# A change to a kernel

A Trainium2 kernel in raw Bass. Each change is traced through the code before it is run; then its result is given, and at the end why.

## The inputs

The reference program's inputs, by name, type and shape:

~~~text
x: float32 [8, 512, 256]
ctx_1024: float32 [8, 512, 256]
mask_BxSxS2_if1: int32 [8, 512, 512]
L0_ffn_gate_w: float32 [8, 256]
L0_ffn_gate_up_proj: float32 [8, 2048, 256]
L0_ffn_down_proj: float32 [8, 256, 1024]
L1_xattn_Wq: float32 [256, 256]
L1_xattn_bq: float32 [256]
L1_xattn_Wk: float32 [256, 256]
L1_xattn_bk: float32 [256]
L1_xattn_Wv: float32 [256, 256]
L1_xattn_bv: float32 [256]
L1_xattn_Wo: float32 [256, 256]
L1_xattn_bo: float32 [256]
L1_ffn_Wq: float32 [256, 512]
L1_ffn_Wkv: float32 [256, 1024]
L1_ffn_Ws: float32 [256, 8]
L1_ffn_Wo: float32 [8, 64, 256]
L1_ffn_bo: float32 [8, 256]
~~~

## The kernel

This version passes the check below. Parts that the changes do not touch are left out, as marked.

~~~python
from contextlib import ExitStack
import concourse.bass as bass
from concourse import mybir
ALU = mybir.AluOpType
ACT = mybir.ActivationFunctionType
AX = mybir.AxisListType
F32 = mybir.dt.float32
BF16 = mybir.dt.bfloat16
F32R = mybir.dt.float32r
I32 = mybir.dt.int32
U32 = mybir.dt.uint32
P = 128
B, S, D = 8, 512, 256
KC = D // P
TB = S // P
NT = B * TB
E, F = 8, 1024
FC = F // P
TOPK = 2
XT = 2 * P
# ... lines 21 to 26 stand in the diff
MASKED = -2.0 ** 32
class Names:
    def __init__(self, nc, ctx, tag):
        self.nc, self.ctx, self.tag, self.sems = nc, ctx, tag, []
    def sb(self, name, shape, dt=F32):
        return self.ctx.enter_context(self.nc.sbuf_tensor(f"{self.tag}_{name}", shape, dt))
    def ps(self, name, shape, dt=F32):
        return self.ctx.enter_context(self.nc.psum_tensor(f"{self.tag}_{name}", shape, dt))
    def sem(self, name):
        self.sems.append(self.ctx.enter_context(self.nc.semaphore(f"{self.tag}_{name}")))
        return self.sems[-1]
def constants(nc, ident, before, ones, iota8):
    with ExitStack() as ctx:
        m = Names(nc, ctx, "const")
        filled, done = m.sem("filled"), m.sem("done")
        block = ctx.enter_context(nc.Block())
        @block.gpsimd
        def _(pool):
            pool.memset(ident[:, :], 0.0).then_inc(filled, 1)
            pool.memset(before[:, :], 0.0).then_inc(filled, 1)
            pool.memset(ones[:, :], 1.0).then_inc(done, 1)
            for e in range(E):
                pool.memset(iota8[:, e:e + 1], float(e)).then_inc(done, 1)
            pool.wait_ge(filled, 2)
            pool.affine_select(out=ident[:, :], in_=ident[:, :], compare_op=ALU.not_equal, fill=1.0,
                               base=0, pattern=[[-1, P]], channel_multiplier=1).then_inc(done, 1)
            pool.affine_select(out=before[:, :], in_=before[:, :], compare_op=ALU.is_ge, fill=1.0,
                               base=0, pattern=[[-1, P]], channel_multiplier=1).then_inc(done, 1)
            pool.wait_ge(done, E + 3)
    return m.sems
def rstd_steps(act, dve, *, var, std, rstd, eps, stats_ready, std_ready, rstd_ready):
    if act is not None:
        act.wait_ge(stats_ready, 1)
        act.activation(std, var, ACT.Sqrt, bias=eps).then_inc(std_ready, 1)
# ... lines 61 to 67 stand in the diff
        mv = m.sb("mv", [P, NT, 2])
        std = m.sb("std", [P, NT])
        rstd = m.sb("rstd", [P, NT])
        eps = m.sb("eps", [P, 1])
        ctxT = m.sb("ctxT", [P, KC, B * S])
        gq = m.sb("gq", [P, KC, B * S])
        xn = m.sb("xn", [P, TB, D])
        gk = m.sb("gk", [P, KC, S])
# ... lines 76 to 83 left out
        xnT = m.ps("xnT", [P, KC, S])
        att = [m.ps(f"att{i}", [P, TB, D]) for i in range(2)]
# ... lines 86 to 90 left out
        x_in_done = [m.sem(f"x_in{i}") for i in range(4)]
# ... lines 92 to 100 left out
        x_added, st2_done = m.sem("x_added"), m.sem("st2_done")
# ... lines 102 to 105 left out
        xv = x_in.rearrange("(t p) d -> p t d", p=P)
        @block.sync
        def _(sp):
            for i in range(4):
                sp.dma_start(x[:, i * TB * 2:(i + 1) * TB * 2, :], xv[:, i * TB * 2:(i + 1) * TB * 2, :]).then_inc(x_in_done[i], 16)
            sp.dma_start(ctxT[:, :, :], ctxT_in.rearrange("(c p) n -> p c n", p=P)).then_inc(ctx_in, 16)
            for w, name in ((wk, "wkT"), (wv, "wvT")):
                sp.dma_start(w[:, :, :], io[name].rearrange("(c p) n -> p c n", p=P)).then_inc(kv_w_in, 16)
            sp.dma_start(bk[:, :], io["bk"].rearrange("(c p) -> p c", p=P), allow_slow_non_contiguous=True).then_inc(kv_w_in, 16)
            for b in range(B):
                sp.wait_ge(kl_ready, b * KC + KC)
                sp.dma_start(k_d[b * 2 * D:(b + 1) * 2 * D, :].rearrange("(r c p) n -> p r c n", r=2, p=P),
                             kp[:, b % 2, :, :, :].bitcast(F32)).then_inc(k_put[b % 2], 16)
# ... lines 119 to 124 stand in the diff
        @block.gpsimd
        def _(pool):
            pool.memset(vst[:, :, :, :, :, :], 1.0).then_inc(ones_set, 1)
        @block.tensor
        def _(pe):
            def keys(b, c):
                if b:
                    pe.wait_ge(kl_ready, b * KC - KC + c + 1)
                for i in range(KC):
                    last = pe.matmul(kv[c][:, :], wk[:, i, c * P:(c + 1) * P], ctxT[:, i, b * S:(b + 1) * S], start=(i == 0), stop=(i == KC - 1))
# ... lines 135 to 165 left out
            for b in range(B):
                pe.wait_ge(at_ready, b * KC + (KC + 1))
                pe.wait_ge(x_added, b + 1)
# ... lines 169 to 176 left out
        def _(act):
# ... lines 178 to 186 left out
            act.activation(minus[:, :], ident[:, :], ACT.Copy, scale=-1.0).then_inc(minus_set, 1)
# ... lines 188 to 193 left out
            for b in range(B):
                act.wait_ge(k1_ready, b + 1)
                act.activation(gk[:, :, :], ctxT[:, :, b * S:(b + 1) * S], ACT.Gelu).then_inc(gk_ready, 1)
# ... lines 197 to 200 left out
                for r, full, ready in ((0, k_full, kh_ready), (1, kl_full, kl_ready)):
                    for c in range(KC):
                        act.wait_ge(full, b * KC + c + 1)
                        act.activation(kp[:, b % 2, r, c, :], kv[c][:, :], ACT.Identity, bias=bk[:, c:c + 1]).then_inc(ready, 1)
            act.wait_ge(mx_ready, B)
            for b in range(B):
                act.wait_ge(at_ready, b * KC + 1)
                for c in range(KC):
                    act.activation(ex[:, c, :], gq[:, c, b * S:(b + 1) * S], ACT.Exp,
                                   bias=negmax[:, b * KC + c:b * KC + c + 1], accum_out=esum[:, c:c + 1]).then_inc(ex_ready, 1)
# ... lines 211 to 215 left out
        def _(dve):
# ... lines 217 to 230 left out
            def normalise(tile):
                for i in range(TB):
                    t = tile + i
                    dve.tensor_scalar(xn[:, i, :], x[:, bass.ds(t, 1), :], mv[:, bass.ds(t, 1), 0],
                                      rstd[:, bass.ds(t, 1)], ALU.subtract, ALU.mult).then_inc(xn_ready, 1)
            normalise(0)
            with dve.Fori(0, B) as b:
# ... lines 238 to 240 left out
                dve.tensor_scalar(k1[:, :, :], gk[:, :, :], 1.0, None, ALU.add).then_inc(k1_ready, 1)
                dve.wait_ge(k1_ready, b + 2)
                dve.wait_ge(gq_ready, b + 2)
                for c in range(KC):
                    dve.scalar_tensor_tensor(out=junk[:, c, :], in0=gq[:, c, bass.ts(b, S)], scalar=1.0, in1=k1[:, c, :],
                                             op0=ALU.add, op1=ALU.mult, accum_out=qk[:, c, :]).then_inc(qk_ready, 1)
                dve.wait_ge(qk_ready, (b + 1) * KC)
                dve.tensor_scalar(qk[:, :, :], qk[:, :, :], 1.0 / D ** 0.5, None, ALU.mult).then_inc(qks_ready, 1)
                dve.wait_ge(qks_ready, b + 1)
                for c in range(KC):
                    dve.tensor_scalar(gq[:, c, bass.ts(b, S)], gq[:, c, bass.ts(b, S)], 1.0, qk[:, c, :],
                                      ALU.add, ALU.mult).then_inc(en_ready, 1)
# ... lines 253 to 257 left out
            for i in range(2):
                dve.memset(junk[:, 0, i:i + 1], 0.0).then_inc(x_added, 1)
            def attend(b, par):
# ... lines 261 to 263 left out
                for c in range(KC):
                    dve.scalar_tensor_tensor(out=at[:, par, c, :], in0=ex[:, c, :], scalar=rsum[:, c:c + 1],
                                             in1=ctxT[:, c, bass.ds(b * S, S)], op0=ALU.mult, op1=ALU.mult).then_inc(at_ready, 1)
            def add(b, par):
                dve.wait_ge(att_ready, b + 1)
                dve.tensor_tensor(x[:, bass.ds(b * TB, TB), :], att[par][:, :, :], x[:, bass.ds(b * TB, TB), :], ALU.add).then_inc(x_added, 1)
                dve.wait_ge(x_added, b + 3)
                for i in range(TB):
                    dve.bn_stats(stats[:, bass.ds(b * TB + i, 1), :], x[:, bass.ds(b * TB + i, 1), :]).then_inc(st2_done, 1)
# ... lines 273 to 278 left out
            add(B - 2, 0)
            add(B - 1, 1)
            dve.wait_ge(st2_done, NT)
    return m.sems
def load_expert(queue, io, e, raw, w_in):
    queue.dma_start(raw[0][:, :, :], io["gateupT"][e].rearrange("(c p) f -> p c f", p=P)).then_inc(w_in, 16)
    queue.dma_start(raw[1][:, :, :], io["downT"][e].rearrange("(c p) d -> p c d", p=P)).then_inc(w_in, 16)
def split_expert(pool, e, raw, parts, ones, w_in, loads, heads_done, w_ready):
    blocks = [(raw[0][:, c, i * 4 * P:(i + 1) * 4 * P], parts[0][e % 2][:, :, c, i * 4 * P:(i + 1) * 4 * P])
              for c in range(KC) for i in range(2 * F // (4 * P))]
    blocks += [(raw[1][:, 2 * i:2 * i + 2, :].rearrange("p a d -> p (a d)"),
                parts[1][e % 2][:, :, 2 * i:2 * i + 2, :].rearrange("p r a d -> p r (a d)")) for i in range(FC // 2)]
    pool.wait_ge(w_in, 32 * loads)
    for w, part in blocks:
        last = pool.tensor_tensor(part[:, 0, :].rearrange("p (t n) -> p t n", n=P), w.rearrange("p (t n) -> p t n", n=P),
                                  ones[:, :].rearrange("p (a n) -> p a n", a=1).to_broadcast([P, 4, P]), ALU.mult)
    last.then_inc(heads_done, 1)
    pool.wait_ge(heads_done, e + 1)
# ... lines 297 to 303 stand in the diff
        std, rstd, eps = m.sb("std", [P, NT]), m.sb("rstd", [P, NT]), m.sb("eps", [P, 1])
        zeros = m.sb("zeros", [P, 2 * D])
        gateT = m.sb("gateT", [P, KC, E])
        xt = m.sb("xt", [P, 2, KC, P])
        logit = m.sb("logit", [P, NT, E])
        top = m.sb("top", [P, NT, 8])
        topi = m.sb("topi", [P, NT, 8], U32)
        topf = m.sb("topf", [P, NT, 8])
        hot = m.sb("hot", [P, TOPK, NT, E])
        both = m.sb("both", [P, NT, E])
        held = m.sb("held", [P, NT // TB, E])
        cum = m.sb("cum", [P, NT // TB + 1, E])
        ecap = m.sb("ecap", [P, E])
        counts = m.sb("counts", [P, E])
        tiles_i = m.sb("tiles_i", [P, E], I32)
        tiles_f = m.sb("tiles_f", [P, E])
        start = m.sb("start", [P, E + 1])
        shift = m.sb("shift", [P, E])
        pad_at = m.sb("pad_at", [P, E], I32)
        pos = m.sb("pos", [P, NT, E])
# ... lines 324 to 335 stand in the diff
        xn_ready, xtp_ready, xt_ready, lg_ready, lg_out = (m.sem("xn_ready"), m.sem("xtp_ready"), m.sem("xt_ready"),
# ... lines 337 to 344 stand in the diff
                  for c in range(KC) for i in range(2 * F // (4 * P))]
        pieces += [(raw[1][:, 2 * i:2 * i + 2, :].rearrange("p a d -> p (a d)"),
                    parts[1][0][:, :, 2 * i:2 * i + 2, :].rearrange("p r a d -> p r (a d)")) for i in range(FC // 2)]
        NG = NT // TB
        @block.sync
        def _(sp):
            sp.dma_start(gateT[:, :, :], io["gateT"].rearrange("(c p) e -> p c e", p=P)).then_inc(gate_in, 16)
            load_expert(sp, io, 0, raw, w_in)
            sp.wait_ge(zero_set, 1)
            sp.dma_start(outs[NT * TOPK * P:MAXT * XT, :].rearrange("(p r) d -> p r d", p=P),
                         zeros[:, 0:D].rearrange("p (a d) -> p a d", a=1).to_broadcast([P, MAXT * XT // P - NT * TOPK, D])).then_inc(spare_zeroed, 16)
            sp.wait_ge(w_ready, 1)
            load_expert(sp, io, 1, raw, w_in)
            sp.wait_ge(pads_ready, 1)
            for e in range(E):
                at = sp.value_load(pad_at[0:1, e:e + 1], min_val=0, max_val=(E - 1) * CAP + NT * P)
                sp.dma_start(rows[bass.ds(at, XT), :].rearrange("(p r) d -> p (r d)", p=P), zeros[:, :]).then_inc(padded, 16)
# ... lines 362 to 364 left out
        def _(pe):
# ... lines 366 to 373 left out
            def ranks(g):
# ... lines 375 to 378 left out
                pe.matmul(out[:, :, :], before[:, :], both[:, g * TB:(g + 1) * TB, :], start=True, stop=False)
                for k in range(TB - 1):
                    pe.matmul(out[:, k + 1:TB, :], ones[:, :], both[:, g * TB + k:g * TB + k + 1, :].to_broadcast([P, TB - 1 - k, E]),
                              start=False, stop=False, skip_group_check=True)
                pe.wait_ge(cum_ready, g + 1)
                pe.matmul(out[:, :, :], ones[:, :], cum[:, g:g + 1, :].to_broadcast([P, TB, E]), start=False, stop=True).then_inc(rank_ready, 1)
            pe.wait_ge(gate_in, 16)
            for t in range(NT):
                pe.wait_ge(xn_ready, t + 1)
# ... lines 388 to 394 stand in the diff
                if t >= TB and t % TB == 2:
                    ranks(t // TB - 1)
# ... lines 397 to 403 stand in the diff
            rstd_steps(act, None, var=mv[:, :, 1], std=std[:, :], rstd=None, eps=eps[:, 0:1],
                       stats_ready=stats_ready, std_ready=std_ready, rstd_ready=None)
            for t in range(NT):
                act.wait_ge(xtp_ready, t + 1)
                if t >= 2:
                    act.wait_ge(lg_ready, t - 1)
                act.copy(xt[:, t % 2, :, :], xtp[t % 2][:, :, :]).then_inc(xt_ready, 1)
                if t >= 2 * TB and t % 2 == 0:
                    i = (t - 2 * TB) // 2
                    w, part = pieces[i]
                    if i == 0:
                        act.wait_ge(w_in, 32)
                    act.copy(part[:, 0, :], w).then_inc(piece_ready if i < len(pieces) - 1 else heads_done, 1)
            act.wait_ge(diff_ready, 1)
            act.activation(wtmp[:, 1, :], wtmp[:, 0, :], ACT.Exp).then_inc(exp_ready, 1)
# ... lines 419 to 431 stand in the diff
            def then(ins):
                n[0] += 1
                ins.then_inc(step, 1)
                dve.wait_ge(step, n[0])
# ... lines 436 to 443 stand in the diff
                dve.wait_ge(lg_ready, (g + 1) * TB)
                dve.tensor_copy(logit[:, ts, :], lg[g % 2][:, :, :]).then_inc(lg_out, 1)
                dve.wait_ge(lg_out, g + 1)
                for t in range(g * TB, (g + 1) * TB):
                    last = dve.max(top[:, t, :], logit[:, t, :])
                then(last)
                for t in range(g * TB, (g + 1) * TB):
                    last = dve.max_index(topi[:, t, :], top[:, t, :], logit[:, t, :])
                then(last)
                then(dve.tensor_copy(topf[:, ts, :], topi[:, ts, :]))
                for j in range(TOPK):
                    ins = dve.tensor_tensor(hot[:, j, ts, :], topf[:, ts, j:j + 1].to_broadcast([P, TB, E]), per_expert(iota8[:, :]), ALU.is_equal)
                then(ins)
                dve.tensor_tensor(both[:, ts, :], hot[:, 0, ts, :], hot[:, 1, ts, :], ALU.add).then_inc(both_ready, 1)
            def count(g):
                dve.wait_ge(both_ready, g + 1)
                then(dve.tensor_reduce(held[:, g, :], both[:, g * TB:(g + 1) * TB, :].rearrange("p t e -> p e t"), AX.X, ALU.add))
                dve.tensor_tensor(cum[:, g + 1, :], cum[:, g, :], held[:, g, :], ALU.add).then_inc(cum_ready, 1)
                dve.wait_ge(cum_ready, g + 2)
            def position(g):
                ts = slice(g * TB, (g + 1) * TB)
                dve.wait_ge(rank_ready, g + 1)
                dve.tensor_tensor(pos[:, ts, :], rank[g % 2][:, :, :], per_expert(ecap[:, :]), ALU.add).then_inc(rank_out, 1)
                dve.wait_ge(rank_out, g + 1)
                for j in range(TOPK):
                    ins = dve.tensor_tensor(picked[:, j, ts, :], hot[:, j, ts, :], pos[:, ts, :], ALU.mult)
                then(ins)
                then(dve.tensor_reduce(placef[:, :, ts], picked[:, :, ts, :], AX.X, ALU.add))
                dve.tensor_copy(target[:, :, ts], placef[:, :, ts]).then_inc(placed, 1)
            def low(i):
                dve.wait_ge(piece_ready if i < len(pieces) - 1 else heads_done, i + 1 if i < len(pieces) - 1 else 1)
# ... lines 475 to 477 left out
            for t in range(NT):
                last = dve.bn_aggr(mv[:, t, :], stats[:, t, :])
            last.then_inc(stats_ready, 1)
            then(dve.tensor_scalar(ecap[:, :], iota8[:, :], float(CAP), None, ALU.mult))
            dve.memset(cum[:, 0, :], 0.0).then_inc(cum_ready, 1)
            rstd_steps(None, dve, var=None, std=std[:, :], rstd=rstd[:, :], eps=None,
# ... lines 484 to 488 left out
            for g in range(NG):
                choose(g)
                count(g)
                if g + 2 < NG:
                    normalise(g + 2)
                position(g)
                if g >= 2:
                    low(2 * g - 4)
# ... lines 497 to 504 stand in the diff
            then(dve.tensor_copy(tiles_f[:, :], tiles_i[:, :]))
            then(dve.memset(start[:, 0:1], 0.0))
            for e in range(E):
                then(dve.tensor_tensor(start[:, e + 1:e + 2], start[:, e:e + 1], tiles_f[:, e:e + 1], ALU.add))
            dve.tensor_copy(tile_at[:, :], start[:, :])
# ... lines 510 to 515 stand in the diff
            then(ins)
            then(dve.tensor_reduce(moved[:, 0, :, :], picked[:, :, :, :], AX.X, ALU.add))
            then(dve.tensor_tensor(moved[:, 1, :, :], placef[:, :, :], moved[:, 0, :, :], ALU.subtract))
            then(dve.tensor_copy(place[:, :, :], moved[:, 1, :, :]))
            dve.tensor_tensor(wtmp[:, 0, :], top[:, :, 1], top[:, :, 0], ALU.subtract).then_inc(diff_ready, 1)
            dve.wait_ge(exp_ready, 1)
# ... lines 522 to 528 stand in the diff
        H = XT // P
        xin = m.sb("xin", [P, H, D])
        xp = m.sb("xp", [P, 2, KC, XT], F32R)
        sg = m.sb("sg", [P, 2, 2, XT])
        h = m.sb("h", [P, FC, XT])
        hp = m.sb("hp", [P, 2, FC, XT], F32R)
        y = m.sb("y", [P, H, D])
        xtp = m.ps("xtp", [P, KC, XT])
        gp = [m.ps(f"gp{i}", [P, 2, XT]) for i in range(2)]
        up = [m.ps(f"up{i}", [P, 2, XT]) for i in range(2)]
        yp = m.ps("yp", [P, H, D])
        mark = m.ps("mark", [P, P])
        raw_m, made = m.sb("raw_m", [P, 2, S], I32), m.sb("made", [P, 2, S], BF16)
        least, lowest = m.sb("least", [P, 2, S]), m.sb("lowest", [P, 1])
# ... lines 543 to 549 stand in the diff
        block = ctx.enter_context(nc.Block())
        Q = FC // 2
        PIECES = B * S // P
        def bound(eng, e):
            return eng.value_load(tile_at[0:1, e:e + 1], min_val=1 if e else 0, max_val=MAXT)
        @block.sync
# ... lines 556 to 575 stand in the diff
                for c in range(KC):
                    for i in range(H):
                        last = pe.transpose(xtp[:, c, i * P:(i + 1) * P], xin[:, i, c * P:(c + 1) * P], ident[:, :])
                last.then_inc(xtp_ready, 1)
            pe.transpose(xtp[:, 0, 0:P], ident[:, :], ident[:, :]).then_inc(xtp_ready, 1)
            pe.wait_ge(x_in, 16)
            turn()
            for e in range(E):
                pe.wait_ge(w_ready, e + 1)
                with pe.Fori(bound(pe, e), bound(pe, e + 1)) as g:
# ... lines 586 to 599 left out
                    pe.wait_ge(x_in, g * 16 + 32)
# ... lines 601 to 612 left out
                pe.transpose(mark[:, :], ident[:, :], ident[:, :]).then_inc(expert_done, 1)
            pe.wait_ge(flag_step, 1)
            pe.matmul(summed[:, :], ones[:, :], lowest[:, :], start=True, stop=True).then_inc(flag_step, 1)
        @block.scalar
        def _(act):
            def head():
                act.copy(xp[:, 0, :, :], xtp[:, :, :]).then_inc(xh_ready, 1)
            act.copy(y[:, 0, 0:P], ident[:, :]).then_inc(y_ready, 1)
            act.wait_ge(y_ready, 1)
            act.dma_start(outs[0:P, 0:P], y[:, 0, 0:P]).then_inc(stored, 16)
            act.wait_ge(made_ready, 1)
            act.dma_start(bias[0:2 * P, :].rearrange("(h p) n -> p h n", p=P), made[:, :, :]).then_inc(bias_stored, 16)
# ... lines 625 to 627 left out
            with act.Fori(0, tiles) as g:
                act.wait_ge(made_ready, g + 1)
                piece = (g % PIECES) * (2 * P)
                act.dma_start(raw_m[:, :, :], io["masks"][bass.ds(piece, 2 * P), :].rearrange("(h p) n -> p h n", p=P)).then_inc(raw_in, 16)
# ... lines 632 to 645 left out
                act.dma_start(outs[bass.ts(g, XT), :].rearrange("(h p) d -> p h d", p=P), y[:, :, :]).then_inc(stored, 16)
                act.wait_ge(made_ready, g + 2)
                act.dma_start(bias[bass.ds(piece, 2 * P), :].rearrange("(h p) n -> p h n", p=P), made[:, :, :]).then_inc(bias_stored, 16)
# ... lines 649 to 652 left out
        def _(dve):
            def tail(n):
                dve.wait_ge(xh_ready, n)
                dve.tensor_tensor(xp[:, 1, :, :], xtp[:, :, :], xp[:, 0, :, :].bitcast(F32), ALU.subtract).then_inc(xl_ready, 1)
# ... lines 657 to 663 left out
            with dve.Fori(0, bound(dve, E)) as g:
                for q in range(Q):
                    dve.wait_ge(u_ready, g * Q + (q + 1))
                    dve.wait_ge(s_ready, g * Q + (q + 1))
                    dve.tensor_tensor(h[:, 2 * q:2 * q + 2, :], up[q % 2][:, :, :], sg[:, q % 2, :, :], ALU.mult).then_inc(h_ready, 1)
# ... lines 669 to 675 left out
                dve.tensor_scalar(made[:, :, :], raw_m[:, :, :], 0.0, MASKED, ALU.is_equal, ALU.mult).then_inc(made_ready, 1)
# ... lines 677 to 680 left out
            dve.tensor_reduce(lowest[:, :], least[:, :, :], AX.XY, ALU.min).then_inc(flag_step, 1)
            dve.wait_ge(flag_step, 2)
            dve.tensor_scalar(flag[:, :], summed[:, :], 0.0, None, ALU.is_lt).then_inc(flag_step, 1)
def cross_attention(nc, io, outs, x, weight, place, ident, ones, bias, flag, q_d, k_d, v_d, weights, w_in, s_weights, s_wo):
    with ExitStack() as ctx:
        m = Names(nc, ctx, "ca")
        HALF, RM = P // 2, 3 * DK
# ... lines 688 to 692 left out
        ptick, dtick = m.sb("ptick", [P, 3]), m.sb("dtick", [P, 6])
        got = [m.sb(f"got{i}", [P, TB, TOPK, D]) for i in range(2)]
        st6, mv, rstd, wk1 = m.sb("st6", [P, TB, 6]), m.sb("mv", [P, TB, 2]), m.sb("rstd", [P, TB]), m.sb("wk1", [P, 5, TB])
        xn, xT = m.sb("xn", [P, TB, D]), m.sb("xT", [P, KC, S])
# ... lines 697 to 704 left out
                         + [m.sb("raw", [P, KC, SH * SDK])]))
# ... lines 706 to 752 left out
        def _(sp):
            def load_bias(b, par):
                sp.dma_start(nb[:, par, :, :], bias[bass.ds(b * S, S), :].rearrange("(t p) n -> p t n", p=P)).then_inc(nb_in, 16)
            def load_bias_T(b, par):
                sp.dma_start(nbT[:, par, :, :], bias[bass.ds(b * S + B * S, S), :].rearrange("(t p) n -> p t n", p=P)).then_inc(nbT_in, 16)
# ... lines 758 to 766 left out
            def load_k(g, b):
                for j in range(2):
                    for r in range(3):
                        lo = j * HALF + r * DK
                        sp.dma_start(k_stack[g][lo:lo + DK, :, :].bitcast(F32), rows_of(k_d, b, r // 2, j, g)).then_inc(stack_in[g], 16)
                    lo = j * HALF + RM
                    sp.dma_start(q_stack[g][lo:lo + 2, :, :].bitcast(F32),
                                 zrow[:, :].rearrange("p (a n) -> p a n", a=1).to_broadcast([2, HG // 2, S])).then_inc(stack_in[g], 16)
# ... lines 775 to 779 left out
            def load_v(g, b):
                n = TB * HG * 32
                sp.dma_start(vw[:, g, :, :, :].rearrange("p t h d -> p (t h d)"), v_d[bass.ds(b * P, P), g * n:(g + 1) * n]).then_inc(vw_in[g], 16)
            for name in ("wq", "wo"):
                sp.dma_start(weights[name][:, :, :], io[name + "T"].rearrange("(c p) n -> p c n", p=P)).then_inc(w_in, 16)
            for name in ("bq", "bv"):
                sp.dma_start(weights[name][:, :], io[name].rearrange("(c p) -> p c", p=P), allow_slow_non_contiguous=True).then_inc(w_in, 16)
            sp.dma_start(bo[:, :], io["bo"].rearrange("(a n) -> a n", a=1).to_broadcast([P, D])).then_inc(w_in, 16)
# ... lines 788 to 802 left out
            for n in s_weights:
                sp.dma_start(s_raw[n][:, :, :], io[n].rearrange("(c p) n -> p c n", p=P)).then_inc(sw_in, 16)
            sp.dma_start(s_wo[:, :, :], io["sWo"].rearrange("(c p) n -> p c n", p=P)).then_inc(sw_in, 16)
# ... lines 806 to 830 left out
        def _(pe):
# ... lines 832 to 834 left out
            def max_rows(n, a, par):
                bank_free(n)
                pe.wait_ge(max_done, a * RUNS + RUNS + 2)
                pe.transpose(misc[0:HG * TB, 0:P], negmax[:, par, :, :, :].rearrange("p j i t -> p (j i t)"), ident[:, :]).then_inc(misc_full, 1)
# ... lines 839 to 875 left out
            def score_a(g, b, s, a, masked):
                r, t, i, j = s // 2, s // HG, s % 2, 1 - s // 2 % 2
                rows = slice(j * HALF, (j + 1) * HALF)
# ... lines 879 to 890 left out
            def score_b(g, b, s, u, masked):
                t, i, j = s // HG, s % 2, s // 2 % 2
                rows = slice(j * HALF, (j + 1) * HALF)
# ... lines 894 to 945 left out
            pe.wait_ge(w_in, 16 * 5)
# ... lines 947 to 968 left out
        def _(act):
            def load_k(g):
                for j in range(2):
                    for r in range(3):
                        lo = j * HALF + r * DK
                        act.dma_start(k_stack[g][lo:lo + DK, :, :].bitcast(F32),
                                      k_d[r // 2 * D + g * HG * DK:r // 2 * D + (g + 1) * HG * DK, :].rearrange("(i j d) n -> j d i n", j=2, d=DK)[j]).then_inc(stack_in[g], 16)
                    lo = j * HALF + RM
                    act.dma_start(q_stack[g][lo:lo + 2, :, :].bitcast(F32),
                                  zrow[:, :].rearrange("p (a n) -> p a n", a=1).to_broadcast([2, HG // 2, S])).then_inc(stack_in[g], 16)
# ... lines 979 to 991 left out
            for g in range(G):
                act.activation(q_stack[g][:, :, :].rearrange("p i (t n) -> p (i t) n", n=P),
                               ones[:, :].rearrange("p (a n) -> p a n", a=1).to_broadcast([P, 2 * TB, P]), ACT.Copy, scale=0.0).then_inc(set_up, 1)
# ... lines 995 to 997 left out
            act.wait_ge(w_in, 16 * 5)
# ... lines 999 to 1022 left out
        def _(pool):
            def root(b):
                pool.wait_ge(mv_ready, b * TB + TB)
                pool.tensor_tensor(wk1[:, 2, :], mv[:, :, 1], wk1[:, 3, :], ALU.add).then_inc(ve_ready, 1)
                pool.wait_ge(ve_ready, b + 1)
                pool.tensor_tensor(wk1[:, 0, :], wk1[:, 2, :], wk1[:, 4, :], ALU.pow).then_inc(rs_step, 1)
            def split_q(c, n, b):
# ... lines 1030 to 1035 left out
                pool.tensor_tensor(qp[:, 0, c, :].rearrange("p (t n) -> p t n", n=P), qf[:, c, :].rearrange("p (t n) -> p t n", n=P),
                                   ones[:, :].rearrange("p (a n) -> p a n", a=1).to_broadcast([P, TB, P]), ALU.mult).then_inc(q_head, 1)
                pool.wait_ge(q_head, b * KC + c + 1)
                pool.tensor_tensor(qp[:, 1, c, :], qf[:, c, :], qp[:, 0, c, :].bitcast(F32), ALU.subtract).then_inc(qp_ready, 1)
            def split_rows(n, g, a):
# ... lines 1041 to 1043 left out
                pool.tensor_tensor(mrow[:, 0, :], mfull[:, :], ones[0:HG * TB, :], ALU.mult).then_inc(mh_ready, 1)
# ... lines 1045 to 1053 left out
            def add_bias(b):
                pool.wait_ge(xn_ready, b * TB + TB)
                pool.tensor_tensor(x[:, bass.ds(b * TB, TB), :], x[:, bass.ds(b * TB, TB), :],
                                   bo[:, :].rearrange("p (a n) -> p a n", a=1).to_broadcast([P, TB, D]), ALU.add).then_inc(bo_added, 1)
            def gather(b, tile, i):
                for j in range(TOPK):
                    at = place[:, j, b * TB + tile:b * TB + tile + 1] if isinstance(b, int) else pick[:, j, tile:tile + 1]
                    pool.indirect_dma_start(got[i][:, tile, j, :], None, outs, bass.IndirectOffsetOnAxis(ap=at, axis=0)).then_inc(gathered[i], 16)
# ... lines 1062 to 1243 left out
def self_attention(nc, io, x, mv, rstd, ident, ones, iota8, xT_d, gT_d, weights, wo, bo3):
    with ExitStack() as ctx:
# ... lines 1246 to 1259 left out
        parts, mrow = m.sb("parts", [P, 2, P], F32R), m.sb("mrow", [4 * TB, P], F32R)
# ... lines 1261 to 1281 left out
        xn = outT[:, :, :].rearrange("p (i c) s -> p i (c s)", i=2).rearrange("p i (t d) -> p i t d", d=D)
# ... lines 1283 to 1321 left out
        HALF = NT // 2
# ... lines 1323 to 1397 left out
        def _(pe):
# ... lines 1399 to 1401 left out
            def max_rows(n, a, par):
                bank_free(n)
                pe.wait_ge(ml_ready, a + 1)
                pe.matmul(misc[:, 0:P], parts[:, par, :], identr[:, :], start=True, stop=True).then_inc(misc_full, 1)
# ... lines 1406 to 1661 left out
        def _(pool):
            def gated(c, u):
                pool.wait_ge(factor_ready, u + 1)
                pool.wait_ge(av_free, u + 1)
                pool.tensor_tensor(outT[:, c, :], avs[:, :], factor[:, :], ALU.mult).then_inc(outT_ready, 1)
            def split_max(a, par):
                n = 2 * TB
                pool.wait_ge(max_done, a * SLOTS + (SLOTS + 2))
                pool.tensor_tensor(parts[:, par, 0:n], negmax[:, par, :, :].rearrange("p h t -> p (h t)"), ones[:, 0:n], ALU.mult).then_inc(mh_ready, 1)
# ... lines 1671 to 1673 left out
            def root(group):
                lo, hi = GROUPS[group][0] * TB, GROUPS[group][1] * TB
                pool.wait_ge(mv_ready, hi)
                pool.tensor_tensor(wk1[:, 2, lo:hi], mv[:, lo:hi, 1], wk1[:, 3, lo:hi], ALU.add).then_inc(ve_ready, 1)
# ... lines 1678 to 1691 left out
            pool.memset(parts[:, :, :].bitcast(F32), 0.0).then_inc(set_up, 1)
# ... lines 1693 to 1716 left out
            with pool.Fori(0, B) as b:
                for g in range(C):
# ... lines 1719 to 1722 left out
                    pool.tensor_tensor(acc[:, :, :], pr[:, 0, :, :], pr[:, 1, :, :], ALU.add).then_inc(acc_done, 1)
                    for t in (2, 3):
                        pool.wait_ge(exp_done, u * TB + (t + 3))
                        pool.wait_ge(acc_done, u * 3 + (t + 2))
                        pool.tensor_tensor(acc[:, :, :], acc[:, :, :], pr[:, t, :, :], ALU.add).then_inc(acc_done, 1)
# ... lines 1728 to 1731 left out
        def _(dve):
            def maximum(par, s, a):
# ... lines 1734 to 1737 left out
                dve.tensor_reduce(negmax[:, par, h, t:t + 1], na[s % 2][:, :], AX.X, ALU.max, negate=True).then_inc(max_done, 1)
# ... lines 1739 to 1746 left out
            def gate(n, u):
# ... lines 1748 to 1750 left out
                dve.tensor_tensor(factor[:, :], misc[:, :], rec[:, :], ALU.mult).then_inc(factor_ready, 1)
                dve.wait_ge(factor_ready, u + 1)
                dve.memset(tick[:, :], 0.0).then_inc(misc_free, 1)
            def add(n, i, b):
# ... lines 1755 to 1757 left out
                dve.tensor_tensor(tiles, misc[:, :].rearrange("p (t n) -> p t n", t=2), tiles, ALU.add).then_inc(misc_free, 1)
# ... lines 1759 to 1761 left out
            def then(ins):
                count[0] += 1
                ins.then_inc(step, 1)
                dve.wait_ge(step, count[0])
            def statistics(b):
                for i in range(b * TB, (b + 1) * TB):
                    dve.bn_stats(st6[:, i, :], x[:, i, :]).then_inc(st_ready, 1)
                for i in range(b * TB, (b + 1) * TB):
                    dve.wait_ge(st_ready, i + 1)
                    dve.bn_aggr(mv[:, i, :], st6[:, i, :]).then_inc(mv_ready, 1)
            def deviation(group):
# ... lines 1773 to 1775 left out
                dve.tensor_tensor(z, y, y, ALU.mult).then_inc(rs_step, 1)
                dve.wait_ge(rs_step, k + 2)
                dve.tensor_tensor(z, wk1[:, 2, lo:hi], z, ALU.mult).then_inc(rs_step, 1)
                dve.wait_ge(rs_step, k + 3)
                dve.tensor_scalar(z, z, -0.5, 1.5, ALU.mult, ALU.add).then_inc(rs_step, 1)
                dve.wait_ge(rs_step, k + 4)
                dve.tensor_tensor(rstd[:, lo:hi], y, z, ALU.mult).then_inc(rs_step, 1)
                dve.wait_ge(rs_step, k + 5)
            def normalise(b):
                if b >= 2:
                    dve.wait_ge(turned, b * KC - KC)
                for i in range(TB):
                    n = b * TB + i
                    dve.tensor_scalar(xn[:, b % 2, i, :], x[:, n, :], mv[:, n, 0:1], rstd[:, n:n + 1], ALU.subtract, ALU.mult).then_inc(xn_ready, 1)
# ... lines 1790 to 1793 left out
            dve.tensor_copy(identr[:, :], ident[:, :]).then_inc(set_up, 1)
# ... lines 1795 to 1803 left out
            def choose(half):
# ... lines 1805 to 1818 left out
                for i in range(STOP):
                    ins = dve.tensor_tensor(hot3[half][:, i, :, :], top[:, ts, i:i + 1].to_broadcast([P, HALF, SH]), heads, ALU.is_equal)
# ... lines 1821 to 1868 left out
            for i in range(2):
                add(last_job(f"o{i}"), i, B - 1)
            dve.wait_ge(misc_free, last_job("o1") + 1)
def build(nc, io):
    with ExitStack() as ctx:
        m = Names(nc, ctx, "all")
        ident, before, ones = m.sb("ident", [P, P]), m.sb("before", [P, P]), m.sb("ones", [P, P])
        iota8 = m.sb("iota8", [P, E])
        x = m.sb("x", [P, NT, D])
        stats = m.sb("stats", [P, NT, 6])
        mv, rstd = m.sb("mv", [P, NT, 2]), m.sb("rstd", [P, NT])
        weight = m.sb("weight", [P, TOPK, NT])
# ... lines 1881 to 1906 stand in the diff
          s_wo, bo3 = s.sb("wo", [P, SH * SDK // P, D]), s.sb("bo3", [P, D], F32R)
          with ExitStack() as c3:
            w = Names(nc, c3, "cross")
            weights = {"wq": w.sb("wq", [P, KC, D]), "wo": w.sb("wo", [P, KC, D]), "bq": w.sb("bq", [P, KC]), "bv": w.sb("bv", [P, KC]), "bo": w.sb("bo", [P, D])}
            cross_attention(nc, io, outs, x, weight, place, ident, ones, bias, flag, q_d, k_d, v_d, weights, w.sem("w_in"), s_weights, s_wo)
          self_attention(nc, io, x, mv, rstd, ident, ones, iota8, xT_d, gT_d, s_weights, s_wo, bo3)
def layout(a):
    import numpy as np
    f = lambda v: np.ascontiguousarray(v)
    return {
        "x": f(np.reshape(a["x"], (B * S, D))),
        "ctxT": f(np.reshape(a["ctx_1024"], (B * S, D)).T),
# ... lines 1919 to 1931 left out
def kernel(**inputs):
# ... lines 1933 to 1937 left out
    io = {name: nc.dram_tensor(name, v.shape, mybir.dt.from_np(v.dtype), kind="ExternalInput").ap() for name, v in arrays.items()}
    io["out"] = nc.dram_tensor("out", (B * S, D), F32, kind="ExternalOutput").ap()
# ... lines 1940 to 1942 left out
~~~

## The check

Each version is built for the chip and then run in the instruction-level simulator with its race detector on. The run must end, and the outputs must be finite and agree with the reference within bounds. A version can fail by a data race, a semaphore race, a deadlock, NaN or inf, wrong values, a read of memory that it has not written, or a refusal by the build. The simulator fills memory that was never written with NaN and refuses most reads of bytes that still belong to an earlier tile. The race detector takes semaphore waits and drains, with what follows from them, as order. Queue order serves between TensorE's matmuls and transposes, except in the row-tile case below; on another engine it does not order a compute instruction's write after an earlier compute instruction's read, whatever the distance. It also counts as data races, when nothing orders them, two engines on one PSUM bank and 32-partition quadrant, reads included; two matmuls from different row tiles of one tiling mode into one bank and quadrant; and two Pool instructions in which different Q7 cores both read or both write the same 16 partitions, the cores being counted from each operand's start partition. A wait on an engine's compute instruction covers its earlier compute instructions. Most reads of SBUF or PSUM bytes last written under another tensor's name are refused, padding included.

## Change 1, to the kernel above

~~~diff
--- before.py
+++ after.py
@@ -21,6 +21,7 @@
 MAXT = NT * TOPK * P // XT + E - 1
 CAP = NT * P + XT
 EPS = 1e-5
+EARLY = 5
 HEADS, DK = 16, 16
 G, HG = 4, 4
 SH, SDK, STOP = 8, 64, 3
@@ -61,7 +62,7 @@
     if dve is not None:
         dve.wait_ge(std_ready, 1)
         dve.reciprocal(rstd, std).then_inc(rstd_ready, 1)
-def feature_attention(nc, io, x_in, ctxT_in, x, stats, ident, k_d, v_d):
+def feature_attention(nc, io, x_in, ctxT_in, x, stats, ident, k_d, v_d, x_d, x_kept):
     with ExitStack() as ctx:
         m = Names(nc, ctx, "fa")
         st6 = m.sb("st6", [P, NT, 6])
@@ -119,6 +120,8 @@
             for b in range(B):
                 sp.wait_ge(v_ready, b * KC + KC)
                 sp.dma_start(v_d[b * P:(b + 1) * P, :], vst[:, b % 2, :, :, :, :].rearrange("p g t h d -> p (g t h d)")).then_inc(v_put[b % 2], 16)
+                sp.wait_ge(x_added, b + 3)
+                sp.dma_start(x_d[b * S:(b + 1) * S, :].rearrange("(t p) d -> p t d", p=P), x[:, b * TB:(b + 1) * TB, :]).then_inc(x_kept[b], 16)
             for i in range(2):
                 sp.wait_ge(k_put[i], 16 * (B // 2))
                 sp.wait_ge(v_put[i], 16 * (B // 2))
@@ -297,7 +300,7 @@
     for w, part in blocks:
         last = pool.tensor_tensor(part[:, 1, :], w, part[:, 0, :].bitcast(F32), ALU.subtract)
     last.then_inc(w_ready, 1)
-def route(nc, io, rows, outs, x, stats, ident, before, ones, iota8, xn, weight, place, tile_at, row_base, raw, parts, w_in, heads_done, w_ready):
+def route(nc, io, rows, outs, x, x_kept, stats, ident, before, ones, iota8, weight, place, tile_at, row_base, target, scattered, need, raw, parts, w_in, heads_done, w_ready):
     with ExitStack() as ctx:
         m = Names(nc, ctx, "rt")
         mv = m.sb("mv", [P, NT, 2])
@@ -324,12 +327,12 @@
         picked = m.sb("picked", [P, TOPK, NT, E])
         placef = m.sb("placef", [P, TOPK, NT])
         moved = m.sb("moved", [P, 2, TOPK, NT])
-        target = m.sb("target", [P, TOPK, NT], U32)
+        reach, enough, wanted = m.sb("reach", [P, MAXT + 1]), m.sb("enough", [P, MAXT + 1, NT // TB - EARLY]), m.sb("wanted", [P, MAXT + 1])
         wtmp = m.sb("wtmp", [P, 3, NT])
         xtp = [m.ps(f"xtp{i}", [P, KC, P]) for i in range(2)]
         lg = [m.ps(f"lg{i}", [P, TB, E]) for i in range(2)]
         rank = [m.ps(f"rank{i}", [P, TB, E]) for i in range(2)]
-        total = m.ps("total", [P, E])
+        total = m.ps("total", [P, NT // TB, E])
         gate_in, zero_set, spare_zeroed, padded = m.sem("gate_in"), m.sem("zero_set"), m.sem("spare_zeroed"), m.sem("padded")
         eps_set, stats_ready, std_ready, rstd_ready = (m.sem("eps_set"), m.sem("stats_ready"),
                                                        m.sem("std_ready"), m.sem("rstd_ready"))
@@ -337,8 +340,8 @@
                                                            m.sem("lg_ready"), m.sem("lg_out"))
         both_ready, cum_ready, rank_ready, rank_out, total_ready = (
             m.sem(n) for n in ("both_ready", "cum_ready", "rank_ready", "rank_out", "total_ready"))
-        pads_ready, diff_ready, exp_ready, placed, scattered = (
-            m.sem(n) for n in ("pads_ready", "diff_ready", "exp_ready", "placed", "scattered"))
+        pads_ready, diff_ready, exp_ready, placed = (
+            m.sem(n) for n in ("pads_ready", "diff_ready", "exp_ready", "placed"))
         step, piece_ready = m.sem("step"), m.sem("piece_ready")
         block = ctx.enter_context(nc.Block())
         pieces = [(raw[0][:, c, i * 4 * P:(i + 1) * 4 * P], parts[0][0][:, :, c, i * 4 * P:(i + 1) * 4 * P])
@@ -388,7 +391,7 @@
                 if t >= 2:
                     pe.wait_ge(xt_ready, t - 1)
                 for c in range(KC):
-                    last = pe.transpose(xtp[t % 2][:, c, :], xn[:, t, c * P:(c + 1) * P], ident[:, :])
+                    last = pe.transpose(xtp[t % 2][:, c, :], x[:, t, c * P:(c + 1) * P], ident[:, :])
                 last.then_inc(xtp_ready, 1)
                 if t >= 1:
                     gate_tile(t - 1)
@@ -397,7 +400,7 @@
             gate_tile(NT - 1)
             ranks(NG - 1)
             pe.wait_ge(cum_ready, NG + 1)
-            pe.matmul(total[:, :], ones[:, :], cum[:, NG, :], start=True, stop=True).then_inc(total_ready, 1)
+            pe.matmul(total[:, :, :], ones[:, :], cum[:, 1:NG + 1, :], start=True, stop=True).then_inc(total_ready, 1)
         @block.scalar
         def _(act):
             act.wait_ge(eps_set, 1)
@@ -419,13 +422,10 @@
         @block.gpsimd
         def _(pool):
             pool.memset(zeros[:, :], 0.0).then_inc(zero_set, 1)
-            for g in range(NG):
+            for g in range(EARLY):
                 pool.wait_ge(placed, g + 1)
-                for t in range(g * TB, (g + 1) * TB):
-                    for j in range(TOPK):
-                        pool.indirect_dma_start(rows, bass.IndirectOffsetOnAxis(ap=target[:, j, t:t + 1], axis=0),
-                                                xn[:, t, :], None).then_inc(scattered, 16)
-            pool.wait_ge(scattered, 16 * NT * TOPK)
+                scatter(pool, rows, x, target, g, scattered[0])
+            pool.wait_ge(scattered[0], 16 * EARLY * TB * TOPK)
         @block.vector
         def _(dve):
             n = [0]
@@ -436,8 +436,9 @@
             def per_expert(row):
                 return row.rearrange("p (a e) -> p a e", a=1).to_broadcast([P, TB, E])
             def normalise(g):
+                dve.wait_ge(x_kept[g], 16)
                 for t in range(g * TB, (g + 1) * TB):
-                    dve.tensor_scalar(xn[:, t, :], x[:, t, :], mv[:, t, 0:1], rstd[:, t:t + 1],
+                    dve.tensor_scalar(x[:, t, :], x[:, t, :], mv[:, t, 0:1], rstd[:, t:t + 1],
                                       ALU.subtract, ALU.mult).then_inc(xn_ready, 1)
             def choose(g):
                 ts = slice(g * TB, (g + 1) * TB)
@@ -497,8 +498,8 @@
                     last = low(2 * g - 3)
             last.then_inc(w_ready, 1)
             dve.wait_ge(total_ready, 1)
-            then(dve.tensor_scalar(counts[:, :], total[:, :], 1.0, float(XT - 1), ALU.max, ALU.add))
-            dve.tensor_tensor(shift[:, :], total[:, :], ecap[:, :], ALU.add)
+            then(dve.tensor_scalar(counts[:, :], total[:, NG - 1, :], 1.0, float(XT - 1), ALU.max, ALU.add))
+            dve.tensor_tensor(shift[:, :], total[:, NG - 1, :], ecap[:, :], ALU.add)
             then(dve.tensor_copy(tiles_i[:, :], counts[:, :]))
             dve.tensor_copy(pad_at[:, :], shift[:, :]).then_inc(pads_ready, 1)
             then(dve.tensor_scalar(tiles_i[:, :], tiles_i[:, :], 8, None, ALU.arith_shift_right))
@@ -510,6 +511,14 @@
             then(dve.tensor_scalar(start[:, :], start[:, :], float(XT), None, ALU.mult))
             then(dve.tensor_tensor(shift[:, :], ecap[:, :], start[:, 0:E], ALU.subtract))
             then(dve.tensor_copy(row_base[:, :], shift[:, :]))
+            for i in range((MAXT + 1) // E):
+                last = dve.tensor_scalar(reach[:, i * E:(i + 1) * E], iota8[:, :], float(XT), float((i * E + 1) * XT), ALU.mult, ALU.add)
+            then(last)
+            then(dve.tensor_tensor(enough[:, :, :], total[:, EARLY - 1:NG - 1, 0:1].rearrange("p g a -> p a g").to_broadcast([P, MAXT + 1, NG - EARLY]),
+                                   reach[:, :].rearrange("p (k a) -> p k a", a=1).to_broadcast([P, MAXT + 1, NG - EARLY]), ALU.is_lt))
+            then(dve.tensor_reduce(wanted[:, :], enough[:, :, :], AX.X, ALU.add))
+            then(dve.tensor_scalar(wanted[:, :], wanted[:, :], 1.0, None, ALU.add))
+            then(dve.tensor_copy(need[:, :], wanted[:, :]))
             wide = shift[:, :].rearrange("p (a e) -> p a e", a=1).to_broadcast([P, NT, E])
             for j in range(TOPK):
                 ins = dve.tensor_tensor(picked[:, j, :, :], hot[:, j, :, :], wide, ALU.mult)
@@ -522,7 +531,12 @@
             then(dve.tensor_scalar(wtmp[:, 2, :], wtmp[:, 1, :], 1.0, None, ALU.add))
             then(dve.reciprocal(weight[:, 0, :], wtmp[:, 2, :]))
             then(dve.tensor_tensor(weight[:, 1, :], wtmp[:, 1, :], weight[:, 0, :], ALU.mult))
-def experts(nc, io, rows, outs, ident, ones, tile_at, row_base, bias, flag, raw, parts, w_in, w_more, heads_done, w_ready, done_sems):
+    return m.sems
+def scatter(pool, rows, x, target, g, scattered):
+    for t in range(g * TB, (g + 1) * TB):
+        for j in range(TOPK):
+            pool.indirect_dma_start(rows, bass.IndirectOffsetOnAxis(ap=target[:, j, t:t + 1], axis=0), x[:, t, :], None).then_inc(scattered, 16)
+def experts(nc, io, rows, outs, x, x_d, ident, ones, tile_at, row_base, target, scattered, need, bias, flag, raw, parts, w_in, w_more, heads_done, w_ready, done_sems):
     with ExitStack() as ctx:
         m = Names(nc, ctx, "ex")
         gu_p, dn_p = parts
@@ -543,7 +557,8 @@
         summed = m.ps("summed", [P, 1])
         raw_in, made_ready, least_ready, bias_stored, flag_step = (
             m.sem(n) for n in ("raw_in", "made_ready", "least_ready", "bias_stored", "flag_step"))
-        expert_done = m.sem("expert_done")
+        expert_done, x_back, groups_in = m.sem("expert_done"), m.sem("x_back"), m.sem("groups_in")
+        ptick = m.sb("ptick", [P, NT // TB - EARLY + 1])
         x_in, xtp_ready, xh_ready, xl_ready, g_ready, s_ready, u_ready, h_ready, hh_ready, hl_ready, yp_ready, y_ready, stored = (
             m.sem(n) for n in ("x_in", "xtp_ready", "xh_ready", "xl_ready", "g_ready", "s_ready", "u_ready", "h_ready",
                                "hh_ready", "hl_ready", "yp_ready", "y_ready", "stored"))
@@ -556,20 +571,41 @@
         def _(sp):
             for e in range(E):
                 base = sp.value_load(row_base[0:1, e:e + 1], min_val=0, max_val=(E - 1) * CAP)
+                if e == 1:
+                    sp.wait_ge(groups_in, NT // TB - EARLY + 1)
                 with sp.Fori(bound(sp, e), bound(sp, e + 1)) as g:
                     sp.wait_ge(xtp_ready, g + 1)
+                    if e == 0:
+                        enough = sp.value_load(need[0:1, bass.ds(g, 1)], min_val=1, max_val=NT // TB - EARLY + 1)
+                        sp.wait_ge(groups_in, enough)
                     sp.dma_start(xin[:, :, :], rows[bass.ds(sp.snap(g * XT + base), XT), :].rearrange("(h p) d -> p h d", p=P)).then_inc(x_in, 16)
             sp.wait_ge(xtp_ready, bound(sp, E) + 1)
             sp.dma_start(xin[:, :, :], rows[0:XT, :].rearrange("(h p) d -> p h d", p=P)).then_inc(x_in, 16)
         @block.gpsimd
         def _(pool):
-            pool.sem_clear(range(done_sems[0].num, done_sems[-1].num + 1))
+            for sems in done_sems:
+                pool.sem_clear(range(sems[0].num, sems[-1].num + 1))
+            def arrived(i):
+                if i:
+                    pool.wait_ge(scattered[i], 16 * TB * TOPK)
+                pool.tensor_tensor(ptick[:, i:i + 1], ones[:, 0:1], ones[:, 0:1], ALU.mult).then_inc(groups_in, 1)
+            arrived(0)
+            late = NT // TB - EARLY
+            for i in range(1, late + 1):
+                scatter(pool, rows, x, target, EARLY + i - 1, scattered[i])
+                if i >= 2:
+                    arrived(i - 1)
+            arrived(late)
             split_expert(pool, 1, raw, parts, ones, w_in, 2, heads_done, w_ready)
             for e in range(2, E):
                 pool.wait_ge(w_ready, e)
                 load_expert(pool, io, e, raw, w_more)
+                if e == 2:
+                    for b in range(B):
+                        pool.dma_start(x[:, b * TB:(b + 1) * TB, :], x_d[b * S:(b + 1) * S, :].rearrange("(t p) d -> p t d", p=P)).then_inc(x_back, 16)
                 pool.wait_ge(expert_done, e - 1)
                 split_expert(pool, e, raw, parts, ones, w_more, e - 1, heads_done, w_ready)
+            pool.wait_ge(x_back, 16 * B)
         @block.tensor
         def _(pe):
             def turn():
@@ -1881,26 +1917,27 @@
         place = m.sb("place", [P, TOPK, NT], U32)
         tile_at, row_base = m.sb("tile_at", [P, E + 1], I32), m.sb("row_base", [P, E], I32)
         flag = m.sb("flag", [P, 1], I32)
+        target, need = m.sb("target", [P, TOPK, NT], U32), m.sb("need", [P, MAXT + 1], I32)
+        scattered, x_kept = [m.sem(f"scattered{i}") for i in range(NT // TB - EARLY + 1)], [m.sem(f"x_kept{b}") for b in range(B)]
         rows = nc.dram_tensor("expert_rows", ((E - 1) * CAP + MAXT * XT, D), F32).ap()
         outs = nc.dram_tensor("expert_outs", (MAXT * XT, D), F32).ap()
         bias = nc.dram_tensor("mask_bias", (2 * B * S, S), BF16).ap()
         q_d = nc.dram_tensor("cross_q", ((B + 2) * 2 * D, S), F32).ap()
         k_d = nc.dram_tensor("cross_k", (B * 2 * D, S), F32).ap()
         v_d = nc.dram_tensor("cross_v", (B * P, G * TB * HG * 32), F32).ap()
+        x_d = nc.dram_tensor("residual", (B * S, D), F32).ap()
         xT_d = nc.dram_tensor("normed_T", (2 * D, B * S), F32).ap()
         gT_d = nc.dram_tensor("gates_T", (2 * SH, B * S), F32).ap()
-        done_sems = constants(nc, ident, before, ones, iota8)
-        done_sems += feature_attention(nc, io, io["x"], io["ctxT"], x, stats, ident, k_d, v_d)
+        done_sems = [constants(nc, ident, before, ones, iota8)]
+        done_sems[0] += feature_attention(nc, io, io["x"], io["ctxT"], x, stats, ident, k_d, v_d, x_d, x_kept)
         with ExitStack() as c2:
             w = Names(nc, c2, "moe")
             raw = (w.sb("gu_raw", [P, KC, 2 * F]), w.sb("dn_raw", [P, FC, D]))
             parts = ([w.sb(f"gu_p{i}", [P, 2, KC, 2 * F], F32R) for i in range(2)],
                      [w.sb(f"dn_p{i}", [P, 2, FC, D], F32R) for i in range(2)])
             w_in, w_more, heads_done, w_ready = w.sem("w_in"), w.sem("w_more"), w.sem("heads_done"), w.sem("w_ready")
-            with ExitStack() as c3:
-                xn = Names(nc, c3, "all").sb("xn", [P, NT, D])
-                route(nc, io, rows, outs, x, stats, ident, before, ones, iota8, xn, weight, place, tile_at, row_base, raw, parts, w_in, heads_done, w_ready)
-            experts(nc, io, rows, outs, ident, ones, tile_at, row_base, bias, flag, raw, parts, w_in, w_more, heads_done, w_ready, done_sems)
+            done_sems.append(route(nc, io, rows, outs, x, x_kept, stats, ident, before, ones, iota8, weight, place, tile_at, row_base, target, scattered, need, raw, parts, w_in, heads_done, w_ready))
+            experts(nc, io, rows, outs, x, x_d, ident, ones, tile_at, row_base, target, scattered, need, bias, flag, raw, parts, w_in, w_more, heads_done, w_ready, done_sems)
         with ExitStack() as c2:
           s = Names(nc, c2, "self")
           s_weights = {n: s.sb(n, [P, 2, KC, SH * SDK], F32R) for n in ("sWq", "sWk", "sWv")}
~~~

### Trace

1. The hunks in order.
   - `EARLY = 5` is new.
   - `feature_attention` gains `x_d` and `x_kept`, and its SP queue writes x to `x_d` after each value store.
   - `route` drops `xn`. It takes `target`, `scattered` and `need` from outside and adds `reach`, `enough`, `wanted`.
   - `total` grows to [P, 8, 8].
   - PE transposes x, and the total matmul streams `cum[:, 1:NG + 1, :]`.
   - Pool scatters groups 0..4 only.
   - `normalise` works in place on x after `x_kept[g]`.
   - DVE computes `need`.
   - `experts` adds `x_back`, `groups_in`, `ptick`, late scatters, SP waits on `need`, the x reload, and a clear of two semaphore lists.
   - `build` allocates `target`, `need`, `x_d` and 4 + 8 semaphores.

2. Constants: NT = 32, NG = 8, TB = 4 and XT = 256. MAXT = 32·2·128/256 + 7 = 39, so MAXT+1 = 40 = 5·E and the `reach` loop fills all 40 columns. late = 3, so there are four `scattered` semaphores (0..3) and four `ptick` columns, which match `arrived(0..3)`.

3. Saving x. After two memset increments, add(b) brings `x_added` to b+3, and SP waits for `b + 3`: 3 for b=0, 10 for b=7. All increments come from DVE in queue order, so no other increment can meet the wait. The DMA reads `x[:, b*TB:(b+1)*TB]`, and later adds touch other batches. The next writer of this slice is `normalise(g)` in route, behind `dve.wait_ge(x_kept[g], 16)`. Each `x_kept` receives one DMA, so 16 means that DMA is complete. The row order `(t p)` matches tiles b·4..b·4+3, and group g is batch g.

4. Can SP's new wait block value stores in a cycle? Value store b+1 now follows add(b). The vst writer is left out. `vst[:, b % 2]` and `v_put[b % 2]` suggest that writing batch b needs store b-2, hence add(b-3). The closing `add(B - 2, 0)` and `add(B - 1, 1)` suggest a lag of one, so add(b-3) would come after attend(b-2), whose exponentials are issued earlier on ScalarE than those for batch b. The printed `pe.wait_ge(x_added, b + 1)` needs only add(b-2). The key stores stand in a separate, earlier loop. No printed line closes a cycle, and the unseen ones are not guessed at.

5. In-place normalisation. Input and output are the same elements, fp32 in SBUF, with [P,1] scalars as before. Readers of the result:
   - PE waits `xn_ready >= t + 1`.
   - Pool waits `placed >= g + 1`, and `position(g)` follows `normalise(g)` on DVE, so that wait covers it.
   Of the raw-x readers in the earlier block, the last `bn_stats` are closed by `dve.wait_ge(st2_done, NT)` and the save DMAs of step 3 by `dve.wait_ge(x_kept[g], 16)`. Nothing printed in route needs raw x.

6. Totals. `total` is 64 fp32 = 256 bytes per partition, inside one bank. The rhs is cum entries 1..8, all written when `cum_ready >= 9` (one memset plus eight counts). `total[:, NG - 1, :]` is cum[8], the old value. PSUM feeds only one input of each DVE instruction: `total` beside `ecap`, `total` beside `reach`. The reads follow `dve.wait_ge(total_ready, 1)`.

7. The `need` shapes. `total[:, 4:7, 0:1]` is [P,3,1]; rearranged it is [P,1,3], broadcast to [P,40,3]. `reach` as [P,40,1] broadcasts to the same shape, and so does the output. reach[k] = iota·256 + (i·8+1)·256 = (k+1)·256. The reduction over the last axis gives [P,40]. Each step is inside `then`, so each read follows its write, and `then(last)` covers the five writes before it. The result lies in 1..4, the bounds given to `value_load`.

8. Are the values right? For k=0, with 300 rows of expert 0 after groups 0..4, 300 < 256 is false, so need is 1. For k=1 with totals 300, 500, 600: 300 < 512 and 500 < 512 hold, 600 < 512 does not, so need is 3. `groups_in` = 3 follows `arrived(2)`, after group 6, which carried the total to 600. For the last tile, fewer rows than reach after group 6 gives 4, all groups. `before` is strictly triangular (fill 1 where n > p) and `ranks` adds cum[g], so group g starts exactly at the previous total. A later group never writes below reach[k] once the total has met it.

9. Do SP's reads of `rows` race with late scatters? By step 8 tile k of expert 0 contains no row of a group not yet awaited. Would the detector count the whole destination? The passing route already leaves pad DMAs (after `pads_ready`) and scatters (after `placed`) unordered in `rows`, so whole-tensor accounting would have failed there. For e=1 `sp.wait_ge(groups_in, 4)` stands before the loop, and the final `rows[0:XT]` read follows it too. Pads are now issued before the block in which late scatters run.

10. Pool's order in experts: tick 0; scatter 5; scatter 6, wait `scattered[1]` = 128, tick 1; scatter 7, wait `scattered[2]`, tick 2; wait `scattered[3]`, tick 3. Each group issues 4·2 DMAs of 16 = 128, the full count on its own semaphore. In route, `scattered[0]` waits 16·5·4·2 = 640, also full. Pool waits for nothing from SP or PE here, so SP cannot block it. The ticks write separate columns and read `ones` on equal partitions, so no core crossing arises.

11. `value_load(need[0:1, bass.ds(g, 1)])`: g stays below bound(1), at most 39, inside 40 columns. `need` is I32, written by DVE in route before the block ends. A register count in `wait_ge` already appears as `bound(sp, E) + 1`.

12. The reload. At e=2 Pool has waited for all late scatters, and the early ones in route, so no scatter still reads x. PE's reads belong to the previous block. `x_d` was fully written, because DVE waited all eight `x_kept` in route. The eight DMAs write disjoint slices, and `pool.wait_ge(x_back, 16 * B)` = 128 is the full count, before cross attention reads x. The bytes are the fp32 residual unchanged.

13. Semaphore clears. Route's list runs from `gate_in` to `piece_ready`, allocated in one run. `scattered`, `x_kept` and the moe four lie outside it, in other `Names`. Could experts' own semaphores carry these numbers? The passing code clears the freed feature list while the moe and experts semaphores live, which would destroy `w_in` under lowest-first reuse, so numbers are evidently not reused at once. Are any route increments still pending? PE waits for `gate_in`. The waits for `padded` and `spare_zeroed` can only be in the left-out lines 362 to 364. This is a residual doubt, not a fault seen.

14. Space. Route loses 32 KiB of `xn` and gains under 1 KiB. Cross and self attention carry `target` (256 B) and `need` (160 B) more; growth is small and their totals cannot be formed. About a dozen more semaphores are held, while a second list is cleared for reuse.

15. Weighing. No printed line yields a fault. The riskiest new access is SP's read of an expert-0 tile in `rows` while late groups are scattered. It is closed by `sp.wait_ge(groups_in, enough)` with the threshold of step 8. Remaining doubts are the unseen vst handshake, the pending route DMA increments at the clear, and the small persistent growth. The forecast is that the version should pass.

Verdict before the run: it passes the check (chance of passing: 80 in 100).

### Result

The version passed the check. It also gave the right result on a Trainium2 chip.

## Why change 1 passed

A near version failed with a semaphore race:

~~~text
SemaphoreRace: SP (I-11397) waits for semaphore $100 all_scattered >= 896, which can be met by Pool (I-2617) (incremented it to 656), Pool (I-2620) (incremented it to 672), Pool (I-2623) (incremented it to 688), Pool (I-2626) (incremented it to 704), Pool (I-2629) (incremented it to 720), Pool (I-2632) (incremented it to 736), Pool (I-2635) (incremented it to 752), Pool (I-2638) (incremented it to 768), Pool (I-2641) (incremented it to 784), Pool (I-2644) (incremented it to 800), Pool (I-2647) (incremented it to 816), Pool (I-2650) (incremented it to 832), Pool (I-2653) (incremented it to 848), Pool (I-2656) (incremented it to 864), Pool (I-2659) (incremented it to 880), Pool (I-2662) (incre [cut]
~~~

From that version to this one (the hunks that bear on the fault; 5 others are left out):

~~~diff
--- before.py
+++ after.py
@@ -425,5 +425,6 @@
             for g in range(EARLY):
                 pool.wait_ge(placed, g + 1)
-                scatter(pool, rows, x, target, g, scattered)
+                scatter(pool, rows, x, target, g, scattered[0])
+            pool.wait_ge(scattered[0], 16 * EARLY * TB * TOPK)
         @block.vector
         def _(dve):
@@ -514,8 +515,8 @@
                 last = dve.tensor_scalar(reach[:, i * E:(i + 1) * E], iota8[:, :], float(XT), float((i * E + 1) * XT), ALU.mult, ALU.add)
             then(last)
-            then(dve.tensor_tensor(enough[:, :, :], total[:, 0:NG - 1, 0:1].rearrange("p g a -> p a g").to_broadcast([P, MAXT + 1, NG - 1]),
-                                   reach[:, :].rearrange("p (k a) -> p k a", a=1).to_broadcast([P, MAXT + 1, NG - 1]), ALU.is_lt))
+            then(dve.tensor_tensor(enough[:, :, :], total[:, EARLY - 1:NG - 1, 0:1].rearrange("p g a -> p a g").to_broadcast([P, MAXT + 1, NG - EARLY]),
+                                   reach[:, :].rearrange("p (k a) -> p k a", a=1).to_broadcast([P, MAXT + 1, NG - EARLY]), ALU.is_lt))
             then(dve.tensor_reduce(wanted[:, :], enough[:, :, :], AX.X, ALU.add))
-            then(dve.tensor_scalar(wanted[:, :], wanted[:, :], 1.0, float(16 * TB * TOPK), ALU.add, ALU.mult))
+            then(dve.tensor_scalar(wanted[:, :], wanted[:, :], 1.0, None, ALU.add))
             then(dve.tensor_copy(need[:, :], wanted[:, :]))
             wide = shift[:, :].rearrange("p (a e) -> p a e", a=1).to_broadcast([P, NT, E])
@@ -556,5 +558,6 @@
         raw_in, made_ready, least_ready, bias_stored, flag_step = (
             m.sem(n) for n in ("raw_in", "made_ready", "least_ready", "bias_stored", "flag_step"))
-        expert_done, x_back = m.sem("expert_done"), m.sem("x_back")
+        expert_done, x_back, groups_in = m.sem("expert_done"), m.sem("x_back"), m.sem("groups_in")
+        ptick = m.sb("ptick", [P, NT // TB - EARLY + 1])
         x_in, xtp_ready, xh_ready, xl_ready, g_ready, s_ready, u_ready, h_ready, hh_ready, hl_ready, yp_ready, y_ready, stored = (
             m.sem(n) for n in ("x_in", "xtp_ready", "xh_ready", "xl_ready", "g_ready", "s_ready", "u_ready", "h_ready",
@@ -570,10 +573,10 @@
                 base = sp.value_load(row_base[0:1, e:e + 1], min_val=0, max_val=(E - 1) * CAP)
                 if e == 1:
-                    sp.wait_ge(scattered, 16 * NT * TOPK)
+                    sp.wait_ge(groups_in, NT // TB - EARLY + 1)
                 with sp.Fori(bound(sp, e), bound(sp, e + 1)) as g:
                     sp.wait_ge(xtp_ready, g + 1)
                     if e == 0:
-                        enough = sp.value_load(need[0:1, bass.ds(g, 1)], min_val=16 * TB * TOPK, max_val=16 * NT * TOPK)
-                        sp.wait_ge(scattered, enough)
+                        enough = sp.value_load(need[0:1, bass.ds(g, 1)], min_val=1, max_val=NT // TB - EARLY + 1)
+                        sp.wait_ge(groups_in, enough)
                     sp.dma_start(xin[:, :, :], rows[bass.ds(sp.snap(g * XT + base), XT), :].rearrange("(h p) d -> p h d", p=P)).then_inc(x_in, 16)
             sp.wait_ge(xtp_ready, bound(sp, E) + 1)
@@ -581,7 +584,17 @@
         @block.gpsimd
         def _(pool):
-            pool.sem_clear(range(done_sems[0].num, done_sems[-1].num + 1))
-            for g in range(EARLY, NT // TB):
-                scatter(pool, rows, x, target, g, scattered)
+            for sems in done_sems:
+                pool.sem_clear(range(sems[0].num, sems[-1].num + 1))
+            def arrived(i):
+                if i:
+                    pool.wait_ge(scattered[i], 16 * TB * TOPK)
+                pool.tensor_tensor(ptick[:, i:i + 1], ones[:, 0:1], ones[:, 0:1], ALU.mult).then_inc(groups_in, 1)
+            arrived(0)
+            late = NT // TB - EARLY
+            for i in range(1, late + 1):
+                scatter(pool, rows, x, target, EARLY + i - 1, scattered[i])
+                if i >= 2:
+                    arrived(i - 1)
+            arrived(late)
             split_expert(pool, 1, raw, parts, ones, w_in, 2, heads_done, w_ready)
             for e in range(2, E):
@@ -1907,5 +1919,5 @@
         flag = m.sb("flag", [P, 1], I32)
         target, need = m.sb("target", [P, TOPK, NT], U32), m.sb("need", [P, MAXT + 1], I32)
-        scattered, x_kept = m.sem("scattered"), [m.sem(f"x_kept{b}") for b in range(B)]
+        scattered, x_kept = [m.sem(f"scattered{i}") for i in range(NT // TB - EARLY + 1)], [m.sem(f"x_kept{b}") for b in range(B)]
         rows = nc.dram_tensor("expert_rows", ((E - 1) * CAP + MAXT * XT, D), F32).ap()
         outs = nc.dram_tensor("expert_outs", (MAXT * XT, D), F32).ap()
~~~

The easiest break is SP loading an expert-0 tile from `rows` while groups 5 to 7 are still being scattered. `sp.wait_ge(groups_in, enough)` keeps it right, because `groups_in` rises only through `arrived(i)`. For i of 1 or more that function issues its tick after `pool.wait_ge(scattered[i], 16 * TB * TOPK)`, which is 128, the full sum of the eight DMAs on that group's own semaphore. Group 0..4 rows are closed in `route` by a wait for 640.

The near version counted every group on one semaphore. `need` held 128 times the number of groups, so the message's 896 stands for seven groups, 0 to 6. Pool kept issuing group 7 without waiting, and its increments go on to 1024. Each DMA contributes up to sixteen separate engine increments, so early pieces of group 7 could fill the count to 896 while a group 6 row had not landed. The message shows 656 (640 + 16, group 5's first DMA) and later increments as able to meet the wait; the list is cut before it could show group 7.

The deciding rule is the message's, and the Trainium skill's DMA page supports it: when two in-flight DMAs share a semaphore, a wait for less than their total can pass early, and the page's advice is one semaphore per in-flight slot. On a chip the near version could load stale rows (not run).

The trace in hindsight. The forecast was right. Steps 8 to 10 decided it: step 8 proves which groups a tile needs, step 10 shows each wait taking the full 128 of its own semaphore before the tick. The numbers recount: MAXT 39, 640 for the early groups, 128 for a late one, threshold 3 reached after group 6. Step 10 did not spell out that one shared count would have failed. Step 4 rested on the left-out vst handshake and step 13 on a guess about semaphore number reuse and on unseen waits for `padded` and `spare_zeroed`; the pass settles these doubts for the check, and step 14's open space question too. Step 9's claim about how the detector counts `rows` was an inference that the pass fits.

To carry over. When a consumer is let in at an intermediate count of DMAs still in flight, check whether later DMAs can add to that same semaphore before the earlier ones land. Give each group its own semaphore, waited for in full, and pass progress on through a counter raised only after that wait.
